# A change to a kernel

A Trainium2 kernel in raw Bass. Each change is traced through the code before it is run; then its result is given, and at the end why.

## The inputs

From the reference program:

~~~python
kernel_name = 'mk_decoder_postln_d1_seqx_r8_54f964'
~~~

The reference program's inputs, by name, type and shape:

~~~text
x: float32 [8, 128, 512]
ctx_4096: float32 [8, 128, 512]
L0_attn_w_qkv: float32 [512, 6144]
L0_attn_w_o: float32 [4096, 512]
L0_xattn_Wq: float32 [512, 4096]
L0_xattn_Wk: float32 [512, 1024]
L0_xattn_Wv: float32 [512, 1024]
L0_xattn_Wo: float32 [4096, 512]
L0_xattn_q_norm_w: float32 [128]
L0_xattn_k_norm_w: float32 [128]
L0_ffn_w1q: float32 [1376, 128]
L0_ffn_a1: float32 [2, 512]
L0_ffn_b1: float32 [1376, 2]
L0_ffn_w3q: float32 [1376, 128]
L0_ffn_a3: float32 [2, 512]
L0_ffn_b3: float32 [1376, 2]
L0_ffn_w2q: float32 [512, 344]
L0_ffn_a2: float32 [2, 1376]
L0_ffn_b2: float32 [512, 2]
~~~

## The kernel

This version passes the check below. Parts that the changes do not touch are left out, as marked.

~~~python
from contextlib import ExitStack
import numpy as np
import concourse.bass as bass
from concourse import mybir
F32 = mybir.dt.float32
F32R = mybir.dt.float32r
ACT = mybir.ActivationFunctionType
ALU = mybir.AluOpType
AX = mybir.AxisListType
P = 128
B = 8
S = 128
D = 512
NC = D // P
HD = 128
G = 8
HPG = 4
STEPS = G * B
TOK = B * S
HALF = TOK // 2
SCALE = float(HD) ** -0.5
RMS_EPS = 1e-6
LN_EPS = 1e-5
FF = 1376
QF = FF // 4
# ... lines 26 to 31 stand in the diff
def need(eng, sem, count):
    if isinstance(count, int) and count <= 0:
        return
    eng.wait_ge(sem, count)
def live(g, b, shift):
    return not isinstance(g, int) or 0 <= B * g + b + shift < STEPS
def build(nc, t):
    with ExitStack() as top:
        def alloc(scope, name, shape, dt=F32):
            return scope.enter_context(nc.sbuf_tensor(name, shape, dt))
        def sem(name):
            return top.enter_context(nc.semaphore(name))
        acc = alloc(top, "acc", [P, B, D])
        ident = alloc(top, "ident", [P, P])
# ... lines 46 to 55 left out
        ps = top.enter_context(nc.psum_tensor("ps", [P, 8, 512], F32))
        attn = ExitStack()
        xH = alloc(attn, "xH", [P, NC, TOK], F32R)
        xL = alloc(attn, "xL", [P, NC, TOK], F32R)
        cH = alloc(attn, "cH", [P, NC, TOK], F32R)
# ... lines 61 to 75 stand in the diff
        PH = alloc(attn, "PH", [P, 2, HPG * S], F32R)
        PL = alloc(attn, "PL", [P, 2, HPG * S], F32R)
        OH = alloc(attn, "OH", [P, 2, HPG * S], F32R)
# ... lines 79 to 92 left out
        sq = alloc(only2, "sq", [P, HALF])
        junk = alloc(only2, "junk", [P, 2, HD])
        kss = alloc(only2, "kss", [P, 2, 2])
        kms = alloc(only2, "kms", [P, 2])
        krs = alloc(only2, "krs", [P, 2])
        qms = alloc(only2, "qms", [P, HPG])
# ... lines 99 to 124 stand in the diff
        def pair(name):
            return [sem(f"{name}{a}") for a in range(2)]
        q_done, kv_done, kt_done, sc_done = pair("q_done"), pair("kv_done"), pair("kt_done"), pair("sc_done")
        pt_done, pv_done, o_done = pair("pt_done"), pair("pv_done"), pair("o_done")
        sq_done = sem("sq_done")
        act_kv, act_k, act_p, act_exp, act_q, act_o = (pair(n) for n in (
            "act_kv", "act_k", "act_p", "act_exp", "act_q", "act_o"))
        dve_v, dve_k, dve_max, dve_p, dve_rs, dve_q, dve_o, dve_y = (pair(n) for n in (
            "dve_v", "dve_k", "dve_max", "dve_p", "dve_rs", "dve_q", "dve_o", "dve_y"))
        dve_bias, dve_add, dve_nm, dve_qms = sem("dve_bias"), sem("dve_add"), sem("dve_nm"), sem("dve_qms")
        pool_p = pair("pool_p")
        pool_kms, pool_krs, pool_k, pool_q = sem("pool_kms"), sem("pool_krs"), sem("pool_k"), sem("pool_q")
        in_q = [sem(f"in_q{i}") for i in range(2)]
        in_kv, in_o, in_bias = sem("in_kv"), sem("in_o"), sem("in_bias")
        in_x = [sem(f"in_x{i}") for i in range(2 * NC)]
        in_acc, in_w = sem("in_acc"), sem("in_w")
        in_c = [sem(f"in_c{i}") for i in range(2)]
        act_wq, act_wkv, act_wo = sem("act_wq"), sem("act_wkv"), sem("act_wo")
        pool_wq, pool_wo, dve_wkv, dve_wo = sem("pool_wq"), sem("pool_wo"), sem("dve_wkv"), sem("dve_wo")
        act_x, dve_x, act_c, pool_c = sem("act_x"), sem("dve_x"), sem("act_c"), sem("pool_c")
        z_id, id_ok, half_ok, ones_ok, qkw_ok = sem("z_id"), sem("id_ok"), sem("half_ok"), sem("ones_ok"), sem("qkw_ok")
# ... lines 146 to 154 stand in the diff
        lora2_done, ff_tt2H, ff_tt2L = sem("lora2_done"), sem("ff_tt2H"), sem("ff_tt2L")
        ff_hsH, ff_hsL, down_done, ff_y = sem("ff_hsH"), sem("ff_hsL"), sem("down_done"), sem("ff_y")
        l3_bn, l3_mv, l3_ve, l3_rs, l3_ok, out_ok = (sem(n) for n in ("l3_bn", "l3_mv", "l3_ve", "l3_rs", "l3_ok", "out_ok"))
        def steps(eng, a, step, last):
            for s in range(-4, B):
                step(a, s // B, s % B)
            with eng.Fori(1, G - 1) as g:
                for b in range(B):
# ... lines 163 to 168 stand in the diff
        @block.sync
        def _(sp):
            def load_q(w, m, first=False):
                if not first:
                    need(sp, pool_wq, HPG * w + m - 1)
                sp.dma_start(rawq[:, m % 2], t["wq"][w, m]).then_inc(in_q[m % 2], 16)
            def load_kv(w):
                need(sp, dve_wo, 2 * w)
                need(sp, pool_wo, 2 * w)
                sp.dma_start(rawko[:, 0:NC * 2 * HD], t["wkv"][w]).then_inc(in_kv, 16)
# ... lines 179 to 185 left out
            for i in range(2 * NC):
                n, c = i // NC, i % NC
                cols = slice(n * HALF, (n + 1) * HALF)
# ... lines 189 to 212 left out
            def load_context(j):
                need(sp, pool_c, j - 1)
                sp.dma_start(rawc[:, j % 2], t["cT"][j // 2][:, (j % 2) * HALF:(j % 2 + 1) * HALF]).then_inc(in_c[j % 2], 16)
            load_context(0)
            load_context(1)
            group(0, G - 1, G - 1, True)
            for j in range(2, 2 * NC):
                load_context(j)
# ... lines 221 to 239 stand in the diff
            sp.wait_ge(out_ok, 16 * B)
        @block.tensor
        def _(pe):
            def parts(lH, lL, rH, rL):
                return ((lH, rH), (lH, rL), (lL, rH))
            def project_q(a, g, b):
                gq, half, m = q_block(g, b)
                n = B * g + b + 4
                s = B * g + b
# ... lines 249 to 256 stand in the diff
                    need(pe, dve_lnt, B)
# ... lines 258 to 264 stand in the diff
                need(pe, dve_qms, n)
                for i in range(HPG):
                    mm = pe.matmul(ps[:, B_T, i:i + 1], sq[:, i * S:(i + 1) * S], ones[:, :], start=i == 0,
                                   stop=i == HPG - 1, skip_group_check=True)
                mm.then_inc(sq_done, 1)
            def project_kv(a, g, b):
                s2 = B * g + b + 2
                bb_ = (b + 2) % B
                if bb_ == 0:
                    need(pe, dve_wkv, g + (b + 2) // B + G * a + 1)
                need(pe, dve_v[a], s2)
                if a == 0 and isinstance(g, int) and s2 == 0:
                    pe.wait_ge(dve_x, NC)
                if a == 1 and isinstance(g, int) and s2 == 0:
                    need(pe, pool_c, 2 * NC)
                    need(pe, dve_lnt, B)
                tiles = ((xH, xL),) if a == 0 else ((cH, cL), (xH, xL))
                for j, (sH, sL) in enumerate(tiles):
                    for c in range(NC):
                        tok = slice(bb_ * S, (bb_ + 1) * S)
                        for i, (l, r) in enumerate(parts(sH[:, c, tok], sL[:, c, tok], wkH[:, c, :], wkL[:, c, :])):
                            mm = pe.matmul(ps[:, B_P1, j * 2 * HD:(j + 1) * 2 * HD], l, r,
                                           start=c == 0 and i == 0, stop=c == NC - 1 and i == 2)
                mm.then_inc(kv_done[a], 1)
            def turn_keys(a, g, b):
                s1 = B * g + b + 1
                par = (b + 1) % 2
                if a == 0:
# ... lines 293 to 299 stand in the diff
                mm.then_inc(kt_done[a], 1)
            def scores(a, g, b):
                s = B * g + b
                half, tok = b // 4, slice((b % 4) * S, (b % 4 + 1) * S)
# ... lines 304 to 308 left out
                for h in range(HPG):
                    out = ps[:, B_S + h // 2, h % 2 * 256:h % 2 * 256 + 256]
                    if a == 0:
                        pe.matmul(out, QH[:, half, h, tok], KHL[:, b % 2, :, 0:n], start=True, stop=False,
                                  skip_group_check=True)
                        mm = pe.matmul(out[:, 0:n], QL[:, half, h, tok], KHL[:, b % 2, 0, 0:n], start=False, stop=True,
                                       skip_group_check=True)
                    else:
                        for i, (l, r) in enumerate(parts(QH[:, half, h, tok], QL[:, half, h, tok],
                                                         KHL[:, b % 2, 0], KHL[:, b % 2, 1])):
                            mm = pe.matmul(out, l, r, start=i == 0, stop=i == 2)
# ... lines 320 to 329 left out
            def weigh_values(a, g, b):
# ... lines 331 to 335 left out
                for j in range(a + 1):
                    for i, (l, r) in enumerate(parts(VH[:, v, j], VL[:, v, j], PH[:, j, :], PL[:, j, :])):
                        mm = pe.matmul(ps[:, B_O, :], l, r, start=j == 0 and i == 0, stop=j == a and i == 2)
                mm.then_inc(pv_done[a], 1)
            def project_out(a, g, b):
# ... lines 341 to 344 left out
                for h in range(HPG):
# ... lines 346 to 348 left out
                    for i, (l, r) in enumerate(parts(OH[:, par, tok], OL[:, par, tok], woH[:, h], woL[:, h])):
                        mm = pe.matmul(ps[:, B_Y, :], l, r, start=h == 0 and i == 0, stop=h == HPG - 1 and i == 2)
                mm.then_inc(o_done[a], 1)
            def turn_norm(b):
                need(pe, ln_ok[0], b + 1)
                need(pe, dve_k[0], min(b + STEPS - 4 + 1, STEPS))
                need(pe, dve_q[0], STEPS)
                need(pe, dve_lnt, b)
# ... lines 357 to 369 stand in the diff
                if last and live(g, b, -2):
                    project_out(a, g, b)
                if live(g, b, -1):
# ... lines 373 to 375 left out
                if a == 1 and live(g, b, 4):
                    first = isinstance(g, int) and g < 0
                    if not first:
# ... lines 379 to 389 stand in the diff
            pe.wait_ge(id_ok, 1)
# ... lines 391 to 423 stand in the diff
                    cols = slice(k * P, k * P + rows)
                    tok = slice(n * HALF, (n + 1) * HALF)
                    need(pe, ff_mid, u - 1)
                    for i in range(2):
                        out = ps[0:rows, 2 * (u % 2) + i, :]
                        for j, (l, r) in enumerate(parts(wgH[:, i, cols], wgL[:, i, cols], xsH[:, tok], xsL[:, tok])):
# ... lines 430 to 438 stand in the diff
                tok = slice(b * S, (b + 1) * S)
                if b % 4 == 0:
                    need(pe, ff_hsL, 3 * (b // 4 + 1))
                    need(pe, ff_tt2L, b // 4 + 1)
                need(pe, ff_y, b - 1)
                for k in range(3):
                    rows = KT[k]
# ... lines 446 to 450 left out
        def _(act):
            def high(out, src, scale=1.0):
                return act.activation(out, src, ACT.Copy, scale=scale)
            def split_wq(w, m):
                need(act, in_q[m % 2], 16 * (2 * w + m // 2 + 1))
                high(wqH[:, m], rawq[:, m % 2]).then_inc(act_wq, 1)
            def split_wkv(w):
                need(act, in_kv, 16 * (w + 1))
                high(wkH[:, :, :], rawko[:, 0:NC * 2 * HD].rearrange("p (c n) -> p c n", c=NC)).then_inc(act_wkv, 1)
            def split_wo(w):
# ... lines 461 to 466 stand in the diff
                if live(g, b, 1):
                    need(act, kv_done[a], s + 2)
                    kv = ps[:, B_P1, 0:(a + 1) * 2 * HD].rearrange("p (j n) -> p j n", n=2 * HD)
                    v, par = (b + 1) % 4, (b + 1) % 2
                    high(VH[:, v, 0:a + 1], kv[:, :, HD:2 * HD])
                    if a == 0:
                        act.activation(kraw[:, par, 0:1], kv[:, :, 0:HD], ACT.Copy).then_inc(act_kv[0], 1)
# ... lines 474 to 488 left out
                if live(g, b, 0):
                    need(act, dve_max[a], s + 1)
                    half = b // 4
                    for h in range(HPG):
# ... lines 493 to 495 left out
                        else:
                            x = act.activation(pr[:, h, :], ps[:, B_S + h // 2, (h % 2) * 256:(h % 2 + 1) * 256], ACT.Exp,
                                               bias=nbias[:, h:h + 1], scale=qsc[:, half, h, b % 4:b % 4 + 1],
                                               accum_out=sums[:, h:h + 1])
                    x.then_inc(act_exp[a], 1)
# ... lines 501 to 510 stand in the diff
                    need(act, lnt_done, c + 1)
                    high(xH[:, :, c * S:(c + 1) * S], ps[:, B_P0, :].rearrange("p (c n) -> p c n", c=NC)).then_inc(act_lnt, 1)
                if live(g, b, -1):
# ... lines 514 to 519 stand in the diff
                if b == 6 and refill:
                    need(act, kv_done[a], s + 2)
                    split_wkv(w + 1)
                if live(g, b, 1):
                    need(act, kt_done[a], s + 2)
                    n, par = S * (a + 1), (b + 1) % 2
                    high(KHL[:, par, 0, 0:n], ps[:, B_P0, 0:n], 1.0 if a == 0 else qkw[:, 0:1]).then_inc(act_k[a], 1)
# ... lines 527 to 530 left out
            def split_x(n):
                for c in range(NC):
                    cols = slice(n * HALF, (n + 1) * HALF)
                    act.wait_ge(in_x[n * NC + c], 16)
                    high(xH[:, c, cols], xraw[:, c, cols]).then_inc(act_x, 1)
# ... lines 536 to 538 left out
            split_x(1)
            split_wq(0, 2)
            split_wq(0, 3)
# ... lines 542 to 562 stand in the diff
                    rows = KT[k % 3]
# ... lines 564 to 581 stand in the diff
                return dve.tensor_tensor(out, src, f32(hi), ALU.subtract)
            def split_wkv(w):
                need(dve, act_wkv, w + 1)
                low(wkL[:, :, :], rawko[:, 0:NC * 2 * HD].rearrange("p (c n) -> p c n", c=NC), wkH[:, :, :]).then_inc(dve_wkv, 1)
            def norm_stats(a, b):
                dve.bn_stats(bn6[:, b, :], acc[:, b, :]).then_inc(ln_bn[a], 1)
                need(dve, ln_bn[a], b + 1)
                dve.bn_aggr(mv[:, b, :], bn6[:, b, :]).then_inc(ln_mv[a], 1)
                need(dve, ln_mv[a], b + 1)
                dve.tensor_scalar(ve[:, b:b + 1], mv[:, b, 1:2], LN_EPS, None, ALU.add).then_inc(ln_ve[a], 1)
            def norm_apply(a, b):
# ... lines 593 to 598 stand in the diff
                if live(g, b, 1):
                    need(dve, act_kv[a], s + 2)
                    kv = ps[:, B_P1, 0:(a + 1) * 2 * HD].rearrange("p (j n) -> p j n", n=2 * HD)
                    v = (b + 1) % 4
                    low(VL[:, v, 0:a + 1], kv[:, :, HD:2 * HD], VH[:, v, 0:a + 1]).then_inc(dve_v[a], 1)
                if live(g, b, 0):
# ... lines 605 to 617 left out
                    else:
# ... lines 619 to 624 left out
                        dve.tensor_tensor(nbias[:, :], nmax[:, :], qsc[:, b // 4, :, b % 4], ALU.mult).then_inc(dve_max[1], 1)
                if live(g, b, -1):
                    need(dve, act_p[a], s)
                    for j in range(a + 1):
                        x = low(PL[:, j], ps[:, B_T + j, :], PH[:, j])
# ... lines 630 to 635 stand in the diff
                        low(woL[:, h], rawko[:, h * D:(h + 1) * D], woH[:, h]).then_inc(dve_wo, 1)
                if live(g, b, 0):
                    need(dve, act_exp[a], s + 1)
                    need(dve, pool_p[a], s)
                    dve.reciprocal(rsum[:, :], sums[:, :]).then_inc(dve_rs[a], 1)
                if live(g, b, 4):
# ... lines 642 to 651 stand in the diff
                    low(xL[:, :, c * S:(c + 1) * S], ps[:, B_P0, :].rearrange("p (c n) -> p c n", c=NC),
                        xH[:, :, c * S:(c + 1) * S]).then_inc(dve_lnt, 1)
# ... lines 654 to 664 stand in the diff
                if isinstance(g, int) and s - 2 >= STEPS - B and live(g, b, -2):
                    need(dve, dve_y[a], s - 1)
                    norm_stats(a, s - 2 - (STEPS - B))
                if a == 1 and live(g, b, 4):
                    need(dve, sq_done, s + 5)
                    need(dve, pool_q, s + 4)
                    dve.tensor_scalar(qms[:, :], ps[:, B_T, 0:HPG], HD * RMS_EPS, None, ALU.add).then_inc(dve_qms, 1)
                if live(g, b, 1):
                    need(dve, act_k[a], s + 2)
                    n, par = S * (a + 1), (b + 1) % 2
                    if a == 0:
                        low(KHL[:, par, 1, 0:n], ps[:, B_P0, 0:n], KHL[:, par, 0, 0:n]).then_inc(dve_k[0], 1)
                    else:
                        dve.scalar_tensor_tensor(out=KHL[:, par, 1, 0:n], in0=ps[:, B_P0, 0:n], scalar=qkw[:, 0:1],
                                                 in1=f32(KHL[:, par, 0, 0:n]), op0=ALU.mult, op1=ALU.subtract).then_inc(dve_k[1], 1)
            def split_x(n):
                for c in range(NC):
                    cols = slice(n * HALF, (n + 1) * HALF)
                    need(dve, act_x, n * NC + c + 1)
                    low(xL[:, c, cols], xraw[:, c, cols], xH[:, c, cols]).then_inc(dve_x, 1)
# ... lines 685 to 742 stand in the diff
                    dve.tensor_tensor(acc[:, b, :], ps[:, 6 + b % 2, :], acc[:, b, :], ALU.add).then_inc(ff_y, 1)
                    need(dve, ff_y, b + 1)
                    dve.bn_stats(bn6[:, b, :], acc[:, b, :]).then_inc(l3_bn, 1)
# ... lines 746 to 748 left out
                    dve.tensor_scalar(ve[:, b:b + 1], mv[:, b, 1:2], LN_EPS, None, ALU.add).then_inc(l3_ve, 1)
# ... lines 750 to 755 left out
        def _(pool):
            def low(out, src, hi):
                return pool.tensor_tensor(out, src, f32(hi), ALU.subtract)
# ... lines 759 to 761 left out
            def step(a, g, b):
# ... lines 763 to 792 left out
                if a == 1 and live(g, b, 4):
                    _, half, m = q_block(g, b)
# ... lines 795 to 807 left out
            pool.wait_ge(half_ok, 1)
            for m in range(HPG):
                split_wq(0, m)
# ... lines 811 to 819 stand in the diff
                    rows = KT[k % 3]
                    need(pool, ff_mid, u + 1)
                    src = mid[0:rows, u % 3]
                    out = hs[0:rows, k % 3]
                    if k < 3:
                        if n == 1:
                            need(pool, ff_hsL, k + 1)
                        pool.tensor_copy(out, src).then_inc(ff_hs, 1)
# ... lines 828 to 833 left out
def kernel(x, ctx_4096, L0_attn_w_qkv, L0_attn_w_o, L0_xattn_Wq, L0_xattn_Wk, L0_xattn_Wv, L0_xattn_Wo,
# ... lines 835 to 838 left out
    def arr(v):
        return np.asarray(v)
# ... lines 841 to 853 left out
    def hidden_tiles(w):
        out = np.zeros(w.shape[:-1] + (NT, P), w.dtype)
        for k in range(NT):
# ... lines 857 to 878 stand in the diff
    t = {n: nc.dram_tensor(f"in_{n}", v.shape, F32, kind="ExternalInput").ap() for n, v in data.items()}
    t["out"] = nc.dram_tensor("out", (B, S, D), F32, kind="ExternalOutput").ap()
    build(nc, t)
    r = run_bass_kernel_spmd(nc, [{f"in_{n}": v for n, v in data.items()}], core_ids=[0])
    return r.results[0]["out"]
~~~

## The check

Each version is built for the chip and then run in the instruction-level simulator with its race detector on. The run must end, and the outputs must be finite and agree with the reference within bounds. A version can fail by a data race, a semaphore race, a deadlock, NaN or inf, wrong values, a read of memory that it has not written, or a refusal by the build. The simulator fills memory that was never written with NaN and refuses most reads of bytes that still belong to an earlier tile.

## Change 1, to the kernel above

~~~diff
--- before.py
+++ after.py
@@ -26,6 +26,10 @@
 KT = [128, 128, QF - 256]
 NT = 4 * len(KT)
 LORA = 0.5
+FF_STEPS = {STEPS: (0, 1, 2, 3), STEPS + 1: (4, 5)}
+FF_XS = {STEPS - 2: (0, 1), STEPS - 1: (2, 3), STEPS: (4, 5), STEPS + 1: (6,), STEPS + 2: (7,)}
+FF_TURN = {1: 6, 3: 7}
+FF_LORA = 6
 B_S, B_T, B_O, B_Y, B_P0, B_P1 = 0, 2, 4, 5, 6, 7
 def f32(ap):
     return ap.bitcast(F32)
@@ -61,15 +65,15 @@
         cL = alloc(attn, "cL", [P, NC, TOK], F32R)
         QH = alloc(attn, "QH", [P, 2, HPG, HALF], F32R)
         QL = alloc(attn, "QL", [P, 2, HPG, HALF], F32R)
-        KHL = alloc(attn, "KHL", [P, 2, 2, 2 * S], F32R)
-        VH = alloc(attn, "VH", [P, 4, 2, HD], F32R)
-        VL = alloc(attn, "VL", [P, 4, 2, HD], F32R)
         wqH = alloc(attn, "wqH", [P, HPG, NC, HD], F32R)
         wqL = alloc(attn, "wqL", [P, HPG, NC, HD], F32R)
         wkH = alloc(attn, "wkH", [P, NC, 2 * HD], F32R)
         wkL = alloc(attn, "wkL", [P, NC, 2 * HD], F32R)
         woH = alloc(attn, "woH", [P, HPG, D], F32R)
         woL = alloc(attn, "woL", [P, HPG, D], F32R)
+        KHL = alloc(attn, "KHL", [P, 2, 2, 2 * S], F32R)
+        VH = alloc(attn, "VH", [P, 4, 2, HD], F32R)
+        VL = alloc(attn, "VL", [P, 4, 2, HD], F32R)
         rawq = alloc(attn, "rawq", [P, 2, NC, HD])
         rawko = alloc(attn, "rawko", [P, HPG * D])
         pr = alloc(attn, "pr", [P, HPG, 2 * S])
@@ -99,26 +103,30 @@
         qsc = alloc(only2, "qsc", [P, 2, HPG, HPG])
         only2.close()
         attn.close()
-        x2T = alloc(top, "x2T", [P, NC, TOK])
-        xs = alloc(top, "xs", [P, B, P])
-        xsH = alloc(top, "xsH", [P, TOK], F32R)
-        xsL = alloc(top, "xsL", [P, TOK], F32R)
         wraw = alloc(top, "wraw", [P, 2, NT * P])
         wgH = alloc(top, "wgH", [P, 2, NT * P], F32R)
         wgL = alloc(top, "wgL", [P, 2, NT * P], F32R)
-        braw = alloc(top, "braw", [P, 2, NT * P])
-        bb = alloc(top, "bb", [P, 2, NT * P], F32R)
-        apad = alloc(top, "apad", [P, NC, P])
         w2raw = alloc(top, "w2raw", [P, 3, D])
         w2H = alloc(top, "w2H", [P, 3, D], F32R)
         w2L = alloc(top, "w2L", [P, 3, D], F32R)
-        a2pad = alloc(top, "a2pad", [P, NT, P])
+        apad = alloc(top, "apad", [P, NC, P])
+        xs = alloc(top, "xs", [P, B, P])
+        tt = alloc(top, "tt", [P, TOK], F32R)
+        x2T = alloc(top, "x2T", [P, NC, TOK])
+        xsH = alloc(top, "xsH", [P, TOK], F32R)
+        xsL = alloc(top, "xsL", [P, TOK], F32R)
+        tt2 = alloc(top, "tt2", [P, TOK], F32R)
         b2raw = alloc(top, "b2raw", [P, D])
         bb2 = alloc(top, "bb2", [P, D], F32R)
-        tt = alloc(top, "tt", [P, TOK], F32R)
-        tt2 = alloc(top, "tt2", [P, TOK], F32R)
+        braw = alloc(top, "braw", [P, 2, NT * P])
+        bb = alloc(top, "bb", [P, 2, NT * P], F32R)
+        a2raw = alloc(top, "a2raw", [P, NT, P])
+        a2A = alloc(top, "a2A", [P, NT, P], F32R)
+        a2B = alloc(top, "a2B", [P, NT, P], F32R)
         gate = alloc(top, "gate", [P, 2, HALF])
         mid = alloc(top, "mid", [P, 3, HALF])
+        midH = alloc(top, "midH", [P, 2, HALF], F32R)
+        midL = alloc(top, "midL", [P, 2, HALF], F32R)
         hs = alloc(top, "hs", [P, 3, HALF])
         hsH = alloc(top, "hsH", [P, 3, TOK], F32R)
         hsL = alloc(top, "hsL", [P, 3, TOK], F32R)
@@ -146,9 +154,9 @@
         ln_bn, ln_mv, ln_ve, ln_rs, ln_ok = pair("ln_bn"), pair("ln_mv"), pair("ln_ve"), pair("ln_rs"), pair("ln_ok")
         lnt_done, act_lnt, dve_lnt = sem("lnt_done"), sem("act_lnt"), sem("dve_lnt")
         in_ff = [sem(f"in_ff{i}") for i in range(7)]
-        zero_b = sem("zero_b")
         ff_xs, ff_t_done, ff_x2T, ff_xsH, ff_xsL = sem("ff_xs"), sem("ff_t_done"), sem("ff_x2T"), sem("ff_xsH"), sem("ff_xsL")
         ff_wH, ff_wL, ff_w2H, ff_w2L = sem("ff_wH"), sem("ff_wL"), sem("ff_w2H"), sem("ff_w2L")
+        zero_a2, ff_a2H, ff_a2L, ff_midH, ff_midL = (sem(n) for n in ("zero_a2", "ff_a2H", "ff_a2L", "ff_midH", "ff_midL"))
         ff_bH, ff_bL, ff_b2H, ff_b2L = sem("ff_bH"), sem("ff_bL"), sem("ff_b2H"), sem("ff_b2L")
         lora_done, ff_ttH, ff_ttL = sem("lora_done"), sem("ff_ttH"), sem("ff_ttL")
         up_done, ff_gate, ff_mid, ff_hs = sem("up_done"), sem("ff_gate"), sem("ff_mid"), sem("ff_hs")
@@ -163,6 +171,10 @@
                     step(a, g, b)
             for s in range(STEPS - B, last):
                 step(a, s // B, s % B)
+        def q_bank(g, b):
+            return (B_P0, B_Y, B_O, B_S)[b - 4] if isinstance(g, int) and g < 0 else B_P0
+        def turn_banks(b):
+            return (B_P0, B_P1) if b % 2 == 0 or b == 7 else (B_S, B_S + 1)
         def q_block(g, b):
             return g + (b + 4) // B, (b + 4) // 4 % 2, b % 4
         block = top.enter_context(nc.Block())
@@ -221,19 +233,18 @@
             with sp.Fori(G, 2 * G - 1) as w:
                 group(1, w, w, True)
             group(1, 2 * G - 1, G - 1, False)
-            need(sp, o_done[1], STEPS)
-            need(sp, dve_y[1], STEPS)
-            need(sp, zero_b, 1)
+            need(sp, kv_done[1], STEPS)
             for i in range(2):
                 sp.dma_start(wraw[:, i], t["w13"][i]).then_inc(in_ff[i], 16)
+            for i in range(2):
+                sp.dma_start(braw[:, i], t["b13"][i]).then_inc(in_ff[3], 16)
             sp.dma_start(apad[:, :, :], t["apad"]).then_inc(in_ff[2], 16)
-            for q in range(4):
-                for i in range(2):
-                    sp.dma_start(braw[32 * q + 2 * i:32 * q + 2 * i + 2, i, :], t["b13"][i]).then_inc(in_ff[3], 16)
-                sp.dma_start(b2raw[32 * q:32 * q + 2, :], t["b2T"]).then_inc(in_ff[4], 16)
-            sp.dma_start(a2pad[:, :, :], t["a2pad"]).then_inc(in_ff[5], 16)
             for k in range(3):
                 sp.dma_start(w2raw[0:KT[k], k, :], t["w2T"][128 * k:128 * k + KT[k], :]).then_inc(in_ff[6], 16)
+            need(sp, sc_done[1], STEPS)
+            sp.dma_start(b2raw[:, :], t["b2T"]).then_inc(in_ff[4], 16)
+            need(sp, o_done[1], STEPS)
+            sp.dma_start(a2raw[:, :, :], t["a2pad"]).then_inc(in_ff[5], 16)
             for b in range(B):
                 need(sp, l3_ok, b + 1)
                 sp.dma_start(t["out"][b], acc[:, b, :]).then_inc(out_ok, 16)
@@ -249,8 +260,8 @@
                 if half == 0:
                     need(pe, pool_wq, HPG * (gq + G * a) + m + 1)
                 need(pe, dve_k[a], s + 1)
-                if isinstance(g, int) and s < 0:
-                    need(pe, dve_q[a], n)
+                if isinstance(g, int) and n == 4:
+                    need(pe, dve_q[a], 4)
                 if a == 0 and isinstance(g, int) and n in (0, 4):
                     pe.wait_ge(dve_x, NC * (1 + half))
                 if a == 1 and isinstance(g, int) and n in (0, 4):
@@ -258,7 +269,7 @@
                 for c in range(NC):
                     for i, (l, r) in enumerate(parts(wqH[:, m, c], wqL[:, m, c], xH[:, c, half * HALF:(half + 1) * HALF],
                                                      xL[:, c, half * HALF:(half + 1) * HALF])):
-                        mm = pe.matmul(ps[:, B_P0, :], l, r, start=c == 0 and i == 0, stop=c == NC - 1 and i == 2)
+                        mm = pe.matmul(ps[:, q_bank(g, b), :], l, r, start=c == 0 and i == 0, stop=c == NC - 1 and i == 2)
                 mm.then_inc(q_done[a], 1)
             def square_sums(n):
                 need(pe, act_q[1], n + 1)
@@ -293,7 +304,10 @@
                     need(pe, act_kv[0], s1 + 1)
                 else:
                     need(pe, pool_k, s1 + 1)
-                need(pe, dve_q[a], B * g + b + 5 if live(g, b, 4) else STEPS)
+                if isinstance(g, int) and g < 0:
+                    need(pe, dve_q[a], 1)
+                else:
+                    need(pe, dve_q[a], B * g + b + 5 if live(g, b, 4) else STEPS)
                 for j in range(a + 1):
                     src = kraw[:, par, 0] if a == 0 else kn[:, j]
                     mm = pe.transpose(ps[:, B_P0, j * S:(j + 1) * S], src, ident[:, :])
@@ -357,13 +371,39 @@
                 for c in range(NC):
                     mm = pe.transpose(ps[:, B_P0, c * P:(c + 1) * P], acc[:, b, c * P:(c + 1) * P], ident[:, :])
                 mm.then_inc(lnt_done, 1)
+            def turn_x2(b):
+                need(pe, ff_xs, b + 1)
+                if b == 0:
+                    need(pe, dve_k[1], STEPS)
+                    need(pe, dve_v[1], STEPS)
+                    need(pe, act_exp[1], STEPS)
+                need(pe, ff_xsL, b - 1 if b < 7 else b)
+                one, two = turn_banks(b)
+                for c in range(NC):
+                    pe.transpose(ps[:, one, c * P:(c + 1) * P], acc[:, b, c * P:(c + 1) * P], ident[:, :])
+                pe.transpose(ps[:, two, 0:P], xs[:, b, :], ident[:, :]).then_inc(ff_t_done, 1)
+            def lora_in(n):
+                pe.wait_ge(in_ff[2], 16)
+                need(pe, ff_x2T, B // 2 * (n + 1))
+                need(pe, dve_o[1] if n == 0 else dve_y[1], STEPS)
+                for c in range(NC):
+                    mm = pe.matmul(ps[:, B_O + n, :], apad[:, c, :], x2T[:, c, n * HALF:(n + 1) * HALF],
+                                   start=c == 0, stop=c == NC - 1)
+                mm.then_inc(lora_done, 1)
             def step(a, g, b):
+                static = isinstance(g, int)
+                s = B * g + b
                 if live(g, b, 0):
                     scores(a, g, b)
                 if live(g, b, -1):
                     turn_probs(a, g, b)
+                if static and s == -2:
+                    project_kv(a, g, b)
                 if live(g, b, 4):
                     project_q(a, g, b)
+                if a == 1 and static:
+                    for c in FF_STEPS.get(s, ()):
+                        turn_x2(c)
                 if a == 0 and isinstance(g, int) and B * g + b >= STEPS - 4:
                     turn_norm(B * g + b - (STEPS - 4))
                 last = isinstance(g, int) and B * g + b >= STEPS - 4
@@ -379,11 +419,13 @@
                         square_sums(B * g + b + 4)
                     elif b > 4:
                         square_sums(b - 5)
+                if static and s == -1:
+                    project_kv(a, g, b)
                 if live(g, b, 1):
                     if a == 0 and isinstance(g, int) and STEPS - 4 <= B * g + b:
                         need(pe, dve_lnt, B * g + b - (STEPS - 4) + 1)
                     turn_keys(a, g, b)
-                if live(g, b, 2):
+                if live(g, b, 2) and not (static and s < 0):
                     project_kv(a, g, b)
                 if a == 1 and isinstance(g, int) and (g, b) == (-1, B - 1):
                     square_sums(3)
@@ -391,33 +433,22 @@
             pe.wait_ge(ones_ok, 1)
             steps(pe, 0, step, STEPS + 4)
             steps(pe, 1, step, STEPS + 2)
-            for b in range(B):
-                need(pe, ln_ok[1], b + 1)
-                need(pe, ff_xs, b + 1)
-                need(pe, ff_x2T, 2 * (b - 1))
-                need(pe, ff_xsL, b - 1)
-                for c in range(NC):
-                    pe.transpose(ps[:, b % 2, c * P:(c + 1) * P], acc[:, b, c * P:(c + 1) * P], ident[:, :])
-                pe.transpose(ps[:, 2 + b % 2, 0:P], xs[:, b, :], ident[:, :]).then_inc(ff_t_done, 1)
-            pe.wait_ge(in_ff[2], 16)
-            for n in range(2):
-                need(pe, ff_x2T, 8 + 8 * n)
-                for c in range(NC):
-                    mm = pe.matmul(ps[:, 4 + n, :], apad[:, c, :], x2T[:, c, n * HALF:(n + 1) * HALF],
-                                   start=c == 0, stop=c == NC - 1)
-                mm.then_inc(lora_done, 1)
-            pe.wait_ge(in_ff[5], 16)
+            lora_in(0)
             pe.wait_ge(ff_wL, 2)
             pe.wait_ge(ff_bL, 2)
-            pe.wait_ge(ff_xsL, B)
-            def lora2(n, k):
+            def lora2(u):
+                n, k = u // NT, u % NT
                 rows = KT[k % 3]
-                need(pe, ff_mid, n * NT + k + 1)
-                mm = pe.matmul(ps[:, 4 + n, :], a2pad[0:rows, k, :], mid[0:rows, (n * NT + k) % 3, :],
-                               start=k == 0, stop=k == NT - 1)
-                mm.then_inc(lora2_done, 1)
+                need(pe, ff_midL, u + 1)
+                if u == 0:
+                    pe.wait_ge(ff_a2L, 1)
+                for i, (l, r) in enumerate(((a2A, midH), (a2B, midL))):
+                    x = pe.matmul(ps[:, B_O + n, :], l[0:rows, k, :], r[0:rows, u % 2, :],
+                                  start=k == 0 and i == 0, stop=k == NT - 1 and i == 1, skip_group_check=True)
+                x.then_inc(lora2_done, 1)
             for n in range(2):
                 need(pe, ff_ttL, n + 1)
+                need(pe, ff_xsL, B // 2 * (n + 1))
                 for k in range(NT):
                     u = n * NT + k
                     rows = KT[k % 3]
@@ -430,9 +461,14 @@
                             pe.matmul(out, l, r, start=j == 0, stop=False)
                         mm = pe.matmul(out, bb[:, i, cols], tt[:, tok], start=False, stop=True)
                     mm.then_inc(up_done, 1)
-                    if k >= 1:
-                        lora2(n, k - 1)
-                lora2(n, NT - 1)
+                    if u >= 2:
+                        lora2(u - 2)
+                    if u in FF_TURN:
+                        turn_x2(FF_TURN[u])
+                    if u == FF_LORA:
+                        lora_in(1)
+            lora2(2 * NT - 2)
+            lora2(2 * NT - 1)
             pe.wait_ge(ff_w2L, 1)
             pe.wait_ge(ff_b2L, 1)
             for b in range(B):
@@ -461,6 +497,12 @@
                 need(act, in_o, 16 * (w + 1))
                 for h in range(HPG):
                     high(woH[:, h], rawko[:, h * D:(h + 1) * D]).then_inc(act_wo, 1)
+            def take_x2(b):
+                one, two = turn_banks(b)
+                need(act, ff_t_done, b + 1)
+                act.activation(x2T[:, :, b * S:(b + 1) * S], ps[:, one, :].rearrange("p (c n) -> p c n", c=NC),
+                               ACT.Copy).then_inc(ff_x2T, 1)
+                high(xsH[:, b * S:(b + 1) * S], ps[:, two, 0:P]).then_inc(ff_xsH, 1)
             def step(a, g, b):
                 s = B * g + b
                 w = g + G * a
@@ -501,10 +543,10 @@
                 if live(g, b, 4):
                     _, half, m = q_block(g, b)
                     need(act, q_done[a], s + 5)
-                    x = high(QH[:, half, m], ps[:, B_P0, :], SCALE if a == 0 else 1.0)
+                    x = high(QH[:, half, m], ps[:, q_bank(g, b), :], SCALE if a == 0 else 1.0)
                     if a == 1:
                         need(act, sq_done, s + 4)
-                        x = act.activation(sq[:, :], ps[:, B_P0, :], ACT.Square)
+                        x = act.activation(sq[:, :], ps[:, q_bank(g, b), :], ACT.Square)
                     x.then_inc(act_q[a], 1)
                 if a == 0 and isinstance(g, int) and s >= STEPS - 4:
                     c = s - (STEPS - 4)
@@ -514,6 +556,17 @@
                     need(act, pv_done[a], s)
                     need(act, o_done[a], s - 2)
                     high(OH[:, (b - 1) % 2], ps[:, B_O, :]).then_inc(act_o[a], 1)
+                if a == 1 and isinstance(g, int):
+                    for c in FF_STEPS.get(s, ()):
+                        take_x2(c)
+                    if s in (STEPS - 1, STEPS):
+                        i = s - (STEPS - 1)
+                        act.wait_ge(in_ff[i], 16)
+                        high(wgH[:, i], wraw[:, i]).then_inc(ff_wH, 1)
+                    if s == STEPS:
+                        act.wait_ge(in_ff[3], 16 * 2)
+                        for i in range(2):
+                            high(bb[:, i], braw[:, i]).then_inc(ff_bH, 1)
                 refill = not isinstance(g, int) or (0 <= g < G and w + 1 < 2 * G)
                 if b < 4 and refill:
                     split_wq(w + 1, b)
@@ -542,21 +595,22 @@
             steps(act, 0, step, STEPS + 4)
             act.wait_ge(qkw_ok, 1)
             steps(act, 1, step, STEPS + 2)
-            for i in range(2):
-                act.wait_ge(in_ff[i], 16)
-                high(wgH[:, i], wraw[:, i]).then_inc(ff_wH, 1)
-            for b in range(B):
-                need(act, ff_t_done, b + 1)
-                act.activation(x2T[:, :, b * S:(b + 1) * S], ps[:, b % 2, :].rearrange("p (c n) -> p c n", c=NC),
-                               ACT.Copy).then_inc(ff_x2T, 2)
-                high(xsH[:, b * S:(b + 1) * S], ps[:, 2 + b % 2, 0:P]).then_inc(ff_xsH, 1)
-                if b == 2:
-                    act.wait_ge(in_ff[3], 16 * 8)
-                    for i in range(2):
-                        high(bb[:, i], braw[:, i]).then_inc(ff_bH, 1)
-            for n in range(2):
+            def lora_high(n):
                 need(act, lora_done, n + 1)
-                high(tt[:, n * HALF:(n + 1) * HALF], ps[:, 4 + n, :], LORA).then_inc(ff_ttH, 1)
+                high(tt[:, n * HALF:(n + 1) * HALF], ps[:, B_O + n, :], LORA).then_inc(ff_ttH, 1)
+            def split_mid(u):
+                rows = KT[u % NT % 3]
+                need(act, ff_mid, u + 1)
+                need(act, lora2_done, u - 1)
+                high(midH[0:rows, u % 2], mid[0:rows, u % 3]).then_inc(ff_midH, 1)
+            def finish(n):
+                cols = slice(n * HALF, (n + 1) * HALF)
+                for k in range(3):
+                    need(act, ff_hs, n * NT + 9 + k + 1)
+                    high(hsH[0:KT[k], k, cols], hs[0:KT[k], k, :]).then_inc(ff_hsH, 1)
+                need(act, lora2_done, NT * (n + 1))
+                high(tt2[:, cols], ps[:, B_O + n, :], LORA).then_inc(ff_tt2H, 1)
+            lora_high(0)
             for n in range(2):
                 for k in range(NT):
                     u = n * NT + k
@@ -564,18 +618,31 @@
                     need(act, up_done, u + 1)
                     need(act, ff_mid, u - 1)
                     act.activation(gate[0:rows, u % 2], ps[0:rows, 2 * (u % 2), :], ACT.Silu).then_inc(ff_gate, 1)
-                need(act, lora2_done, NT * (n + 1))
-                high(tt2[:, n * HALF:(n + 1) * HALF], ps[:, 4 + n, :], LORA).then_inc(ff_tt2H, 1)
-                for k in range(3):
-                    need(act, ff_hs, n * NT + 9 + k + 1)
-                    high(hsH[0:KT[k], k, n * HALF:(n + 1) * HALF], hs[0:KT[k], k, :]).then_inc(ff_hsH, 1)
-                if n == 0:
-                    act.wait_ge(in_ff[6], 16 * 3)
-                    for k in range(3):
-                        x = high(w2H[0:KT[k], k], w2raw[0:KT[k], k])
-                    x.then_inc(ff_w2H, 1)
-                    act.wait_ge(in_ff[4], 16 * 4)
-                    high(bb2[:, :], b2raw[:, :]).then_inc(ff_b2H, 1)
+                    if u == 0:
+                        act.wait_ge(in_ff[5], 16)
+                        act.wait_ge(zero_a2, 1)
+                        high(a2A[:, :, :], a2raw[:, :, :])
+                        wide = [v[:, :, :].rearrange("p k (q c) -> p k q c", q=4) for v in (a2B, a2raw)]
+                        for q in range(4):
+                            x = high(wide[0][:, :, q, 0:2], wide[1][:, :, q, 0:2])
+                        x.then_inc(ff_a2H, 1)
+                    if u >= 1:
+                        split_mid(u - 1)
+                    if u in FF_TURN:
+                        take_x2(FF_TURN[u])
+                    if u == FF_LORA:
+                        lora_high(1)
+                    if u == 8:
+                        act.wait_ge(in_ff[6], 16 * 3)
+                        for j in range(3):
+                            x = high(w2H[0:KT[j], j], w2raw[0:KT[j], j])
+                        x.then_inc(ff_w2H, 1)
+                        act.wait_ge(in_ff[4], 16)
+                        high(bb2[:, :], b2raw[:, :]).then_inc(ff_b2H, 1)
+                    if u == NT + 2:
+                        finish(0)
+            split_mid(2 * NT - 1)
+            finish(1)
         @block.vector
         def _(dve):
             def low(out, src, hi):
@@ -593,6 +660,9 @@
                 need(dve, ln_rs[a], b + 1)
                 dve.tensor_scalar(acc[:, b, :], acc[:, b, :], mv[:, b, 0:1], rstd[:, b:b + 1],
                                   ALU.subtract, ALU.mult).then_inc(ln_ok[a], 1)
+            def take_xs(b):
+                need(dve, ff_xsH, b + 1)
+                low(xsL[:, b * S:(b + 1) * S], ps[:, turn_banks(b)[1], 0:P], xsH[:, b * S:(b + 1) * S]).then_inc(ff_xsL, 1)
             def step(a, g, b):
                 s = B * g + b
                 w = g + G * a
@@ -630,6 +700,11 @@
                     x.then_inc(dve_p[a], 1)
                 if isinstance(g, int) and s - 3 >= STEPS - B and live(g, b, -3):
                     norm_apply(a, s - 3 - (STEPS - B))
+                if a == 1 and isinstance(g, int):
+                    for c in FF_XS.get(s, ()):
+                        need(dve, ln_ok[1], c + 1)
+                        dve.tensor_reduce(xs[:, c, :], acc[:, c, :].rearrange("p (c f) -> p f c", c=NC), AX.X,
+                                          ALU.add).then_inc(ff_xs, 1)
                 if b == 2 and live(g, b, -2):
                     for h in range(2):
                         need(dve, act_wo, HPG * w + h + 1)
@@ -642,10 +717,10 @@
                     _, half, m = q_block(g, b)
                     need(dve, act_q[a], s + 5)
                     if a == 0:
-                        dve.scalar_tensor_tensor(out=QL[:, half, m], in0=ps[:, B_P0, :], scalar=SCALE, in1=f32(QH[:, half, m]),
+                        dve.scalar_tensor_tensor(out=QL[:, half, m], in0=ps[:, q_bank(g, b), :], scalar=SCALE, in1=f32(QH[:, half, m]),
                                                  op0=ALU.mult, op1=ALU.subtract).then_inc(dve_q[0], 1)
                     else:
-                        low(QL[:, half, m], ps[:, B_P0, :], QH[:, half, m]).then_inc(dve_q[1], 1)
+                        low(QL[:, half, m], ps[:, q_bank(g, b), :], QH[:, half, m]).then_inc(dve_q[1], 1)
                 if a == 0 and isinstance(g, int) and s >= STEPS - 4:
                     c = s - (STEPS - 4)
                     need(dve, act_lnt, c + 1)
@@ -654,11 +729,27 @@
                 if live(g, b, -1):
                     need(dve, act_o[a], s)
                     low(OL[:, (b - 1) % 2], ps[:, B_O, :], OH[:, (b - 1) % 2]).then_inc(dve_o[a], 1)
+                if a == 1 and isinstance(g, int):
+                    for c in FF_STEPS.get(s, ()):
+                        take_xs(c)
+                    if s in (STEPS - 1, STEPS):
+                        i = s - (STEPS - 1)
+                        need(dve, ff_wH, i + 1)
+                        low(wgL[:, i], wraw[:, i], wgH[:, i]).then_inc(ff_wL, 1)
+                    if s == STEPS:
+                        for i in range(2):
+                            need(dve, ff_bH, i + 1)
+                            for q in (1, 3):
+                                r = slice(32 * q, 32 * q + 32)
+                                x = low(bb[r, i], braw[r, i], bb[r, i])
+                            x.then_inc(ff_bL, 1)
                 refill = not isinstance(g, int) or (0 <= g < G and w + 1 < 2 * G)
                 if b == 6 and refill:
                     split_wkv(w + 1)
                 if live(g, b, -2):
                     bb_ = (b - 2) % B
+                    if a == 0 and isinstance(g, int) and s == 2:
+                        dve.wait_ge(in_acc, 16)
                     need(dve, o_done[a], s - 1)
                     need(dve, dve_y[a], s - 2)
                     dve.tensor_tensor(acc[:, bb_, :], ps[:, B_Y, :], acc[:, bb_, :], ALU.add).then_inc(dve_y[a], 1)
@@ -685,58 +776,62 @@
             split_x(0)
             split_wkv(0)
             split_x(1)
-            dve.wait_ge(in_acc, 16)
             steps(dve, 0, step, STEPS + 4)
             dve.wait_ge(in_w, 32)
             dve.tensor_tensor(qkw[:, :], qw[:, :], kw[:, :], ALU.mult).then_inc(qkw_ok, 1)
             dve.wait_ge(qkw_ok, 1)
             steps(dve, 1, step, STEPS + 3)
-            for b in range(B):
-                need(dve, ln_ok[1], b + 1)
-                dve.tensor_reduce(xs[:, b, :], acc[:, b, :].rearrange("p (c f) -> p f c", c=NC), AX.X, ALU.add).then_inc(ff_xs, 1)
-            for i in range(2):
-                need(dve, ff_wH, i + 1)
-                low(wgL[:, i], wraw[:, i], wgH[:, i]).then_inc(ff_wL, 1)
-            for b in range(B):
-                need(dve, ff_xsH, b + 1)
-                low(xsL[:, b * S:(b + 1) * S], ps[:, 2 + b % 2, 0:P], xsH[:, b * S:(b + 1) * S]).then_inc(ff_xsL, 1)
-            for i in range(2):
-                need(dve, ff_bH, i + 1)
-                for q in (1, 3):
-                    r = slice(32 * q, 32 * q + 32)
-                    x = low(bb[r, i], braw[r, i], bb[r, i])
-                x.then_inc(ff_bL, 1)
-            for n in range(2):
-                need(dve, ff_ttH, n + 1)
+            def lora_low(n, out, hi_done, lo_done):
+                need(dve, hi_done, n + 1)
                 cols = slice(n * HALF, (n + 1) * HALF)
-                dve.scalar_tensor_tensor(out=tt[64:128, cols], in0=ps[64:128, 4 + n, :], scalar=LORA, in1=f32(tt[64:128, cols]),
-                                         op0=ALU.mult, op1=ALU.subtract).then_inc(ff_ttL, 1)
+                dve.scalar_tensor_tensor(out=out[64:128, cols], in0=ps[64:128, B_O + n, :], scalar=LORA,
+                                         in1=f32(out[64:128, cols]), op0=ALU.mult, op1=ALU.subtract).then_inc(lo_done, 1)
+            def split_mid(u):
+                rows = KT[u % NT % 3]
+                need(dve, ff_midH, u + 1)
+                low(midL[0:rows, u % 2], mid[0:rows, u % 3], midH[0:rows, u % 2]).then_inc(ff_midL, 1)
+            def finish(n):
+                cols = slice(n * HALF, (n + 1) * HALF)
+                for k in range(3):
+                    need(dve, ff_hsH, n * 3 + k + 1)
+                    low(hsL[0:KT[k], k, cols], hs[0:KT[k], k, :], hsH[0:KT[k], k, cols]).then_inc(ff_hsL, 1)
+                lora_low(n, tt2, ff_tt2H, ff_tt2L)
+            lora_low(0, tt, ff_ttH, ff_ttL)
             for n in range(2):
                 for k in range(NT):
                     u = n * NT + k
                     rows = KT[k % 3]
                     need(dve, ff_gate, u + 1)
-                    need(dve, lora2_done, u - 2)
                     need(dve, ff_hs, u - 2)
+                    need(dve, ff_midL, u - 2)
                     dve.tensor_tensor(mid[0:rows, u % 3], ps[0:rows, 2 * (u % 2) + 1, :], gate[0:rows, u % 2],
                                       ALU.mult).then_inc(ff_mid, 1)
-                for k in range(3):
-                    need(dve, ff_hsH, n * 3 + k + 1)
-                    cols = slice(n * HALF, (n + 1) * HALF)
-                    low(hsL[0:KT[k], k, cols], hs[0:KT[k], k, :], hsH[0:KT[k], k, cols]).then_inc(ff_hsL, 1)
-                need(dve, ff_tt2H, n + 1)
-                dve.scalar_tensor_tensor(out=tt2[64:128, cols], in0=ps[64:128, 4 + n, :], scalar=LORA,
-                                         in1=f32(tt2[64:128, cols]), op0=ALU.mult, op1=ALU.subtract).then_inc(ff_tt2L, 1)
-                if n == 0:
-                    need(dve, ff_w2H, 1)
-                    for k in range(3):
-                        x = low(w2L[0:KT[k], k], w2raw[0:KT[k], k], w2H[0:KT[k], k])
-                    x.then_inc(ff_w2L, 1)
-                    need(dve, ff_b2H, 1)
-                    for q in (1, 3):
-                        r = slice(32 * q, 32 * q + 32)
-                        x = low(bb2[r, :], b2raw[r, :], bb2[r, :])
-                    x.then_inc(ff_b2L, 1)
+                    if u == 0:
+                        need(dve, ff_a2H, 1)
+                        wide = [v[:, :, :].rearrange("p k (q c) -> p k q c", q=4) for v in (a2A, a2raw)]
+                        for q in range(4):
+                            x = low(wide[0][:, :, q, 2:4], wide[1][:, :, q, 2:4], wide[0][:, :, q, 2:4])
+                        x.then_inc(ff_a2L, 1)
+                    if u >= 1:
+                        split_mid(u - 1)
+                    if u in FF_TURN:
+                        take_xs(FF_TURN[u])
+                    if u == FF_LORA:
+                        lora_low(1, tt, ff_ttH, ff_ttL)
+                    if u == 8:
+                        need(dve, ff_w2H, 1)
+                        for j in range(3):
+                            x = low(w2L[0:KT[j], j], w2raw[0:KT[j], j], w2H[0:KT[j], j])
+                        x.then_inc(ff_w2L, 1)
+                        need(dve, ff_b2H, 1)
+                        for q in (1, 3):
+                            r = slice(32 * q, 32 * q + 32)
+                            x = low(bb2[r, :], b2raw[r, :], bb2[r, :])
+                        x.then_inc(ff_b2L, 1)
+                    if u == NT + 2:
+                        finish(0)
+            split_mid(2 * NT - 1)
+            finish(1)
             for b in range(B + 1):
                 if b < B:
                     need(dve, down_done, b + 1)
@@ -811,9 +906,7 @@
             steps(pool, 0, step, STEPS + 4)
             steps(pool, 1, step, STEPS + 2)
             pool.wait_ge(o_done[1], STEPS)
-            pool.wait_ge(dve_y[1], STEPS)
-            pool.memset(braw[:, :, :], 0.0)
-            pool.memset(b2raw[:, :], 0.0).then_inc(zero_b, 1)
+            pool.memset(f32(a2B[:, :, :]), 0.0).then_inc(zero_a2, 1)
             for n in range(2):
                 for k in range(NT):
                     u = n * NT + k
@@ -857,22 +950,28 @@
             at = k // 3 * QF + k % 3 * P
             out[..., k, :KT[k % 3]] = w[..., at:at + KT[k % 3]]
         return out
+    def rows(w, *places):
+        out = np.zeros((4, 32, w.shape[1]), w.dtype)
+        for i in places:
+            out[:, 2 * i:2 * i + 2] = w
+        return out.reshape(P, -1)
     def copies(*factors):
         out = np.zeros((factors[0].shape[1], 4, 32), factors[0].dtype)
         for i, f in enumerate(factors):
             out[:, :, 2 * i:2 * i + 2] = f.T[:, None, :]
         return out.reshape(-1, P)
     w13 = np.stack([hidden_tiles(arr(w).T).reshape(P, NT * P) for w in (L0_ffn_w1q, L0_ffn_w3q)])
-    b13 = np.stack([hidden_tiles(arr(w).T).reshape(2, NT * P) for w in (L0_ffn_b1, L0_ffn_b3)])
+    b13 = np.stack([rows(hidden_tiles(arr(w).T).reshape(2, NT * P), i) for i, w in enumerate((L0_ffn_b1, L0_ffn_b3))])
+    b2T = rows(arr(L0_ffn_b2).T, 0, 1)
     apad = copies(arr(L0_ffn_a1), arr(L0_ffn_a3)).reshape(NC, P, P).transpose(1, 0, 2)
-    a2pad = hidden_tiles(copies(arr(L0_ffn_a2)).T).transpose(2, 1, 0)
+    a2pad = hidden_tiles(copies(arr(L0_ffn_a2), arr(L0_ffn_a2)).T).transpose(2, 1, 0)
     data = {
         "xT": arr(x).reshape(TOK, D).T.reshape(NC, P, TOK), "x": arr(x).transpose(1, 0, 2),
         "cT": arr(ctx_4096).reshape(TOK, D).T.reshape(NC, P, TOK),
         "wq": wq, "wkv": wkv, "wo": wo, "bias": bias,
         "qw": arr(L0_xattn_q_norm_w).reshape(P, 1), "kw": arr(L0_xattn_k_norm_w).reshape(P, 1),
         "w13": w13, "b13": b13, "apad": apad, "a2pad": a2pad,
-        "w2T": arr(L0_ffn_w2q).T, "b2T": arr(L0_ffn_b2).T,
+        "w2T": arr(L0_ffn_w2q).T, "b2T": b2T,
     }
     data = {n: np.ascontiguousarray(v) for n, v in data.items()}
     nc = bacc.Bacc("TRN2", target_bir_lowering=False, num_devices=1)
~~~

### Trace

1. Hunks in order.
- Constants: `FF_STEPS`, `FF_XS` schedule feed-forward preparation into the attention tail, `FF_TURN`, `FF_LORA` schedule the rest of it into the up-projection loop.
- Allocation: `KHL/VH/VL` move behind `woL`. The later tiles are reordered; `a2raw, a2A, a2B, midH, midL` are new.
- Semaphores: `zero_b` goes; `zero_a2, ff_a2H, ff_a2L, ff_midH, ff_midL` come.
- `q_bank` gives prologue projections banks 6, 5, 4, 0; `turn_banks` gives 6/7 or 0/1.
- Sync: loads start after `kv_done[1]`, `sc_done[1]`, `o_done[1]`, each reaching STEPS.
- PE: waits loosen in the prologue. `project_kv` moves for s=-2 and s=-1. `turn_x2` runs in steps 64 and 65 and at u=1, 3; `lora_in(1)` runs after u=6; `lora2` is split high/low.
- ACT and DVE: `take_x2`, `take_xs`, the weight splits and `finish` are interleaved; the `in_acc` wait moves to s=2.
- Pool: memset of `a2B`. Host: `rows`, doubled `a2pad`, padded `b13`/`b2T`.

2. Aliasing, in bytes from the start of `attn`. xH, xL, cH, cL fill 0..65536, QH/QL reach 98304, wqH/wqL 114688, wkH/wkL 122880, woH/woL 139264, KHL 143360, VH/VL 151552.
The new tiles are wraw 0..12288, wgH ..24576, wgL ..36864, w2raw ..43008, w2H ..49152, w2L ..55296, apad ..57344, xs ..61440, tt ..65536, x2T ..81920, xsH ..86016, xsL ..90112, tt2 ..94208, b2raw ..96256, bb2 ..98304, braw ..110592, bb ..122880, a2raw ..129024, a2A ..135168, a2B ..141312.
The first loads cover x/c and wq bytes. The last `project_q` (n=63) is at s=59 and the last kv (s2=63) at s=61, so `need(sp, kv_done[1], STEPS)` closes both. b2raw lies in QL and waits for `sc_done[1]`. a2raw lies in woH and waits for `o_done[1]`.

3. Space. hsL ends at 190464. Named attention tiles through OL reach 184320 if OL matches OH; sq, junk and the small tiles follow, with rawc and kn in left-out lines. The full total cannot be formed from the printed lines. The growth over the old feed-forward set is 20480 bytes, but the attention scope appears to reach about the same height. Nothing decisive follows.

4. Algebra of the split LoRA. `a2A` columns 0:2 of each group of 32 hold the high part, and 2:4 hold raw minus high. With midH this gives aH·mH in rows 0:2 and aL·mH in rows 2:4. `a2B` has only columns 0:2 and adds aH·mL.
`b2T = rows(..., 0, 1)` repeats b2 at rows 0:2 and 2:4, so the down projection sums both. Quadrants 1 and 3 of bb2 are low, and 64:128 of tt2 is low. The values agree. Shapes: `w` (2, D) broadcasts into (4, 2, D). The memset through `f32(a2B...)` runs on Pool in SBUF, and ACT waits for `zero_a2` before overwriting.

5. Prologue banks. Does the a=1 prologue overwrite banks 5, 4 and 0 too early? `turn_norm(7)` at s=67 of a=0 waits for `ln_ok[0]` = 8, which follows all the additions from B_Y; their projections follow the reads of the other banks. `scores` at s=0 rewrites bank 0 and needs all four Q heads; its waits are in left-out lines. Moving `project_kv` for s=-1 needs `dve_v[a]` = 1, produced by DVE at s=-1 from kv(0), which PE issued at s=-2. The prologue makes progress.

6. DVE timing for `xs`. `norm_apply` handles blocks 0, 1, 2, 3 at s=59..62, and 4..7 at s=63..66. `FF_XS` at 62, 63, 64, 65, 66 asks for blocks up to 1, 3, 5, 6, 7, each already applied in or before that step. At s=62 DVE first passes `need(dve, act_kv[a], s + 2)` = 64, so cL is free for xs, given that ACT raises `act_kv[1]` after its kv wait (partly left out).

7. PE step s=64 (g=8, b=0, a=1), in issue order. Scores are not live, `turn_probs` handles item 63, and `project_q` is not live.
Then `for c in FF_STEPS.get(s, ()): turn_x2(c)` runs for c = 0, 1, 2, 3. Only afterwards come `if last and live(g, b, -2): project_out` and `if live(g, b, -1):`, whose left-out body is where `weigh_values` for item 63 must be issued: it needs the transposed P of that item, and every step's O is taken in the same step.
- c=0: needs ff_xs ≥ 1 and `dve_k`, `dve_v`, `act_exp` at 64; all can be met. It writes banks 6 and 7.
- c=1: `need(pe, ff_xsL, 0)` is skipped. It writes banks 0 and 1.
- c=2: `need(pe, ff_xsL, b - 1 if b < 7 else b)` becomes ff_xsL ≥ 1, because banks 6 and 7 return.

8. Who raises ff_xsL to 1? DVE does, in `take_xs(0)`, after `need(dve, ff_xsH, 1)`. ff_xsH is raised by ACT's `take_x2(0)`. The only call for c=0 is under `FF_STEPS` at s=64, placed after the block
`need(act, pv_done[a], s)`; `need(act, o_done[a], s - 2)`; `high(OH...)`.
At s=64, live(8, 0, -1) is item 63, so the block is active and ACT waits for pv_done[1] ≥ 64.

9. How large can pv_done[1] be? `mm.then_inc(pv_done[a], 1)` fires once per `weigh_values`, first in step 1 and then once per step. When PE has finished step 63 the count is 63. The 64th increment belongs to step 64, behind `turn_x2(2)` in PE's program order.
The cycle is: PE at `turn_x2(2)` waits for ff_xsL=1; DVE waits for ff_xsH=1; ACT waits for pv_done=64, which PE would issue later. DVE also stops on its own at `need(dve, act_o[a], s)` = 64 before `take_xs`.

10. Could something break the cycle? ACT and DVE queues are in order by the Trainium skill's "PSUM — Partial Sum Buffer", and a PE wait is not skipped by a later matmul. No other line raises ff_xsL for block 0. Could `weigh_values` be issued earlier? The counts `need(act, pv_done[a], s)` and `need(dve, act_p[a], s)` tie it to step s, and its PH/PL operands are produced within step s after `turn_probs`. The printed lines before the `turn_x2` loop contain no such call. `turn_norm`, in a similar place, waits only on the previous block's `dve_lnt`, whose ACT and DVE halves stand before their O blocks; the new takes stand behind theirs.

11. Remaining places, briefly. The main loop has `lora2(u-2)` after up-projection u, with `split_mid(u-1)` behind gate u on ACT and mid u on DVE. midH slot reuse waits for lora2_done ≥ u-1 and mid reuse for ff_midL ≥ u-2. These close. `FF_TURN` takes blocks 6 and 7 at u=1 and u=3, on banks 6/7 both times, with block 7 asking for ff_xsL ≥ 7. That closes as well.

12. Weighing. The layout and arithmetic hold on the printed lines; the unseen prologue waits leave only a possible doubt. The wait of step 7 is met on every schedule and its increment lies behind it on the same queue. The forecast is that the run stops in attention step 64 of the second pass, with PE, ACT and DVE waiting on each other.

Verdict before the run: it deadlocks (chance of passing: 6 in 100).

### Result

The version deadlocked.

~~~text
DeadlockException: Deadlock detected!
simulate(): machine quiescent with 31 timeline(s) still parked — deadlock:
  core 0 I-248: parked on SemWait { wait: SyncWait { sync_type: semaphore, id: 113, ant_name: Some("o_done1"), wait_mode: sem_ge_imm, wait_value: Some(64), wait_reg: None }, receive_overhead_ns: 0 }
  core 0 I-4306: parked on SemWait { wait: SyncWait { sync_type: semaphore, id: 210, ant_name: Some("ff_xsL"), wait_mode: sem_ge_imm, wait_value: Some(1), wait_reg: None }, receive_overhead_ns: 29 }
  core 0 I-5974: parked on SemWait { wait: SyncWait { sync_type: semaphore, id: 111, ant_name: Some("pv_done1"), wait_mode: sem_ge_imm, wait_value: Some(64), wait_reg: None }, receive_overhead_ns: 4 }
  core 0 I-7621: parked on SemWait { wait: SyncWait { sync_type: semaphore, id: 126, ant_name: Some("act_o1"), wait_mode: sem_ge_imm, wait_value: Some(64), wait_reg: None }, receive_overhead_ns: 7 }
[cut]
~~~

## Trying a fix

Steps 7 to 9 found this fault: PE (I-4306) is parked on ff_xsL at 1, I-5974 on pv_done1 at 64, I-7621 on act_o1 at 64. The message is cut. The repair must issue item 63's weighing before `turn_x2(2)`, so the loop moves behind that block.

~~~diff
--- before.py
+++ after.py
@@ -402,7 +402,4 @@
                 if live(g, b, 4):
                     project_q(a, g, b)
-                if a == 1 and static:
-                    for c in FF_STEPS.get(s, ()):
-                        turn_x2(c)
                 if a == 0 and isinstance(g, int) and B * g + b >= STEPS - 4:
                     turn_norm(B * g + b - (STEPS - 4))
@@ -420,4 +417,7 @@
                     elif b > 4:
                         square_sums(b - 5)
+                if a == 1 and static:
+                    for c in FF_STEPS.get(s, ()):
+                        turn_x2(c)
                 if static and s == -1:
                     project_kv(a, g, b)
~~~

PE now issues the 64th `pv_done[1]` increment before it waits for `ff_xsL`, so ACT and DVE reach their takes of block 0. Output projection 62 precedes the turns, and projection 63 follows in step 65, so those counts close. Banks and counts are unchanged. The remaining risk is a second fault in the feed-forward loop, which this run never reached; its printed waits close, so passing is likely. Chance of passing: 85 in 100.

The patched version passed the check.

The run confirms that the turns may stand behind the weighing, and that nothing after step 64 fails this check; it was not run on a chip. The text before the patch says the repair "must issue item 63's weighing before `turn_x2(2)`", which is too strict: moving both ACT's and DVE's takes in front of their O blocks would also break this cycle. The call of `weigh_values` stands in left-out lines; the parked waits and the passing run bear its place out. The patch cures the fault and gives up issuing turns 0 to 3 ahead of projection 62 and weighing 63, and turns 4 and 5 ahead of projection 63.

## Why change 1 failed

The deciding rule is in the code: each engine stops at an unmet wait in its own program order. Before the change the turns and both kinds of take stood behind the attention steps on PE, ACT and DVE, so no attention increment lay behind a wait on a take. The Trainium skill's pages call the ACT and DVE queues strict FIFO and name unsatisfiable semaphore waits as a cause of hangs, so a chip would hang as well (not run).

The trace in hindsight. The forecast was right, by the true cause; steps 7 to 9 decided it.

Step 6 holds: with `s - 3 - (STEPS - B)`, s=59 gives block 0, s=62 block 3 and s=66 block 7, and the `FF_XS` limits "1, 3, 5, 6, 7" hold too. Step 10 is false in one detail: `turn_norm` does not wait "only on the previous block's `dve_lnt`". It also waits for `ln_ok[0]`, `dve_k[0]` and `dve_q[0]`. This does not touch the cycle. Step 12 is false in its words "its increment lies behind it on the same queue": the wait of step 7 is on `ff_xsL`, which DVE raises; what lies behind it on PE's queue is the 64th increment of `pv_done[1]`, on which that raise depends.

The place of `weigh_values` in steps 7 and 10 rested on left-out lines; the parked `pv_done1` wait and the passing run bear it out. The prologue of step 5 and the space of step 3 also rested on left-out lines; the build settles the space, and the patched version settles the prologue for this check. It also bears out step 11, whose loop the first run never reached.

To carry over. When work that reuses a PSUM bank is moved into an existing pipeline step, compare its place on every engine: if the producer waits for a bank to be freed before it issues the step's old work, the consumers that free that bank must not stand behind waits on that old work. A use of a bank that is freed without waiting on that old work, as in turns 0 and 1 here, may stand in front.
